# A change to a kernel

A Trainium2 kernel in raw Bass. Each change is traced through the code before it is run; then its result is given, and at the end why.

## The inputs

From the reference program:

~~~python
kernel_name = 'mk_decoder_postln_d1_seqx_r8_bbb4d6'
~~~

The reference program's inputs, by name, type and shape:

~~~text
x: float32 [16, 128, 128]
ctx_1024: float32 [16, 128, 128]
L0_attn_ln_gamma: float32 [128]
L0_attn_ln_beta: float32 [128]
L0_attn_w_qkv: float32 [128, 3072]
L0_attn_w_out: float32 [1024, 128]
L0_attn_b_out: float32 [128]
L0_ffn_gate_w: float32 [128, 8]
L0_ffn_gate_b: float32 [8]
L0_ffn_w1: float32 [8, 128, 512]
L0_ffn_b1: float32 [8, 512]
L0_ffn_w2: float32 [8, 512, 128]
L0_ffn_b2: float32 [8, 128]
L0_ffn_ln_g: float32 [128]
L0_ffn_ln_b: float32 [128]
~~~

## The kernel

This version passes the check below. Parts that the changes do not touch are left out, as marked.

~~~python
import math
from contextlib import ExitStack
import concourse.bass as bass
from concourse import mybir
F32 = mybir.dt.float32
F32R = mybir.dt.float32r
U32 = mybir.dt.uint32
I32 = mybir.dt.int32
ALU = mybir.AluOpType
ACT = mybir.ActivationFunctionType
AX = mybir.AxisListType
B, N, D = 16, 128, 128
H, HD = 16, 64
PAIRS = H // 2
QUADS = H // 4
E, F = 8, 512
FT = F // 128
CHUNK = 512
EPS = 1e-5
INV_TEMP = 1.0 / 0.9
CROSS_SCALE = float(D) ** -0.5
CHUNKS = [0, 2 * CHUNK, CHUNK, 3 * CHUNK, 4 * CHUNK, 5 * CHUNK]
# ... lines 23 to 31 stand in the diff
ALL_TILES = sum(TILES)
STRIDE = [2048, 1024]
ROWS = [E * S for S in STRIDE]
TAKEN = ALL_TILES * SLOTS
W = D + E
FULL = [T // SLOTS for T in TOKENS]
SCATTERED = [32 * (n1 - n0) for n0, n1 in ROUTED]
# ... lines 39 to 46 stand in the diff
def made(count, most):
    return min(count, most)
# ... lines 49 to 51 left out
    def has(self, k):
        return 0 <= self.b + k < B
# ... lines 54 to 58 left out
def after(eng, sem, count):
    if count > 0:
        eng.wait_ge(sem, count)
def decoder_kernel(nc, x, ctx_kv, ln_gamma, ln_beta, w_qkv, w_out, b_out, gate_w, gate_b,
                   w1, b1, w2, b2, ffn_g, ffn_b, rope, masks, route, out):
    with ExitStack() as stack:
        def sb(name, shape, dt=F32):
            return stack.enter_context(nc.sbuf_tensor(name, shape, dt))
        def sem(name):
            return stack.enter_context(nc.semaphore(name))
        x_slots = [nc.dram_tensor(f"x_slots_{g}", (ROWS[g], W), F32, kind="Internal").ap() for g in range(2)]
        y_tokens = nc.dram_tensor("y_tokens", (TAKEN + 2 * B * N, D), F32, kind="Internal").ap()
# ... lines 71 to 88 left out
        iota8 = routes[:, 0:E]
# ... lines 90 to 102 left out
        ffng_bc = sb("ffng_bc", [128, D])
# ... lines 104 to 106 left out
        half = sb("half", [128, 1])
        euler = sb("euler", [128, 1])
# ... lines 109 to 115 left out
        x_all = sb("x_all", [128, B, W])
# ... lines 117 to 140 left out
        y2 = sb("y2", [128, D])
        x2T = sb("x2T", [128, 2, N])
# ... lines 143 to 156 stand in the diff
        tiles_of = sb("tiles_of", [1, E])
# ... lines 158 to 164 left out
        expert_of = [sb(f"expert_of_{g}", [1, TILES[g]], I32) for g in range(2)]
        row_of = [sb(f"row_of_{g}", [1, TILES[g]], I32) for g in range(2)]
# ... lines 167 to 169 left out
        g_sb = sb("g_sb", [128, 2, FT, SLOTS])
# ... lines 171 to 177 stand in the diff
                self.stats = sb(name + "_stats", [128, tiles, 6])
                self.mv = sb(name + "_mv", [128, tiles, 2])
                self.veps = sb(name + "_veps", [128, tiles])
                self.rstd = sb(name + "_rstd", [128, tiles])
                self.s_stats = sem(name + "_stats_made")
                self.s_mv = sem(name + "_moments_made")
# ... lines 184 to 208 stand in the diff
        s_bout = sem("b_out_loaded")
# ... lines 210 to 237 left out
        s_cdots = sem("cross_dots_masked")
# ... lines 239 to 255 left out
        s_biased = sem("x_biased")
# ... lines 257 to 268 stand in the diff
        s_rsteps = [sem(f"row_{c}_steps_done") for c in range(len(ROUTED))]
        s_rows = sem("rows_made")
        s_tsteps = [sem(f"tile_list_{g}_steps_done") for g in range(2)]
        s_tiles = sem("tile_list_made")
        s_scattered = [sem(f"x2_scattered_{c}") for c in range(len(ROUTED))]
# ... lines 274 to 282 left out
        s_paired = [sem(f"pairs_loaded_{k}") for k in range(len(SETS))]
        s_gated = sem("first_expert_gated")
        s_mixed = sem("experts_mixed")
# ... lines 286 to 292 stand in the diff
            return v.rearrange("(a n) -> a n", a=1).to_broadcast([128, v.shape[0]])
        def group_of(u):
            g = 0 if u < TILES[0] else 1
            return g, u - FIRST[g]
        @block.sync
        def _(sp):
            x_t = x.rearrange("b p d -> p b d")
            sp.dma_start(x_all[:, 0:2, 0:D], x_t[:, 0:2, :]).then_inc(s_x[0], 16)
            for c, col in enumerate(CHUNKS):
                sp.dma_start(wqkv_in[c], w_qkv[:, col:col + CHUNK]).then_inc(s_wqkv[c], 16)
# ... lines 303 to 313 left out
            def clear(g, lo, per):
                dst = x_slots[g][lo:lo + 128 * per].rearrange("(p r) d -> p (r d)", p=128)
# ... lines 316 to 340 left out
            def load(u):
# ... lines 342 to 347 left out
                sp.dma_start(x_in[:, n, :], x_slots[g][bass.ds(row, SLOTS), :]).then_inc(s_x_in[n], 16)
                after(sp, s_h, 2 * (u - W_RING) + 2)
                sp.dma_start(w1_in[:, u % W_RING, :], w1.rearrange("e d f -> (e d) f")[bass.ds(e * D, D), :]
                             ).then_inc(s_w1_in[u % W_RING], 16)
            def scattered(tiles):
                for n in range(Y_RING):
                    sp.wait_ge(s_y_out[n], 16 * len(range(n, tiles, Y_RING)))
            def pair(k):
                n0, n1 = SETS[k]
                src = y_tokens[TAKEN + 2 * N * n0:TAKEN + 2 * N * n1].rearrange("(n p j) d -> p n (j d)", p=N, j=2)
# ... lines 358 to 364 stand in the diff
                sp.wait_ge(s_scattered[c], SCATTERED[c])
            for u in range(LEAD):
                load(u)
# ... lines 368 to 388 stand in the diff
            for dst, src in [(ident[:, :], masks[0]), (vec_rows[0:1, :], ln_gamma.rearrange("(a n) -> a n", a=1)),
                             (vec_rows[1:2, :], ln_beta.rearrange("(a n) -> a n", a=1)),
                             (vec_rows[2:2 + E * FT, :], b1.rearrange("e (f p) -> (e f) p", p=128))]:
                act.dma_start(dst, src).then_inc(s_first, 16)
            def wqkv_high(c):
                act.wait_ge(s_wqkv[c], 16)
                act.activation(wqkv_hi[:, c, :], wqkv_in[c], ACT.Copy).then_inc(s_wqkv_hi, 1)
# ... lines 396 to 401 left out
            def gelu(u, which, e):
                act.wait_ge(s_h, 2 * u + which + 1)
                for j in range(2):
                    f = 2 * which + j
                    ins = act.activation(g_sb[:, u % 2, f, :], h_ps[which][:, j * SLOTS:(j + 1) * SLOTS], ACT.Gelu,
# ... lines 407 to 447 left out
            def iteration(t):
# ... lines 449 to 459 left out
                if t.has(2):
                    after(act, s_proj, 6 * (b + 1))
                    for xn in (xn_f, xn_hi):
                        act.activation(xn[:, t.ring(2), :], turn_ps[:, 2 * N:3 * N], ACT.Identity, bias=beta,
                                       scale=gamma).then_inc(s_xn, 1)
# ... lines 465 to 494 left out
                if t.has(-2):
                    act.wait_ge(s_cprobsT, b - 1)
                    act.activation(cprobsT[:, :], turn_ps[:, 0:N], ACT.Copy).then_inc(s_cprobsT_sb, 1)
                if t.has(1):
                    after(act, s_pv, 2 * b)
                    for j in range(2):
                        act.wait_ge(s_proj, 6 * (b + 1) + 5 + j)
                        act.activation(v_sb[:, t.ring(1), j * CHUNK:(j + 1) * CHUNK], proj_ps[j],
# ... lines 503 to 510 stand in the diff
            def wqkv_low(c):
# ... lines 512 to 520 stand in the diff
                g = GROUP_OF[c]
                pool.wait_ge(s_rows, c + 1)
                pool.wait_ge(s_cleared[g], CLEARED)
                pool.indirect_dma_start(out=x_slots[g], out_offset=bass.IndirectOffsetOnAxis(ap=rows[:, j, n:n + 1], axis=0),
                                        in_=x_all[:, n, :], in_offset=None).then_inc(s_scattered[c], 16)
            def rotate(b, c):
# ... lines 527 to 532 left out
                pool.tensor_tensor(o[:, :, 1, :], co[:, :, 1, :], si[:, :, 0, :], ALU.add).then_inc(s_rot, 1)
            def normalise(b, t):
                pool.wait_ge(s_rden, 4 * b + t + 1)
                pool.tensor_tensor(probs[:, t, :, :], probs[:, t, :, :],
                                   rden[:, t, :].unsqueeze(2).to_broadcast([128, 4, N]),
                                   ALU.mult).then_inc(s_probs, 1)
            def shift(c):
                n0, n1 = ROUTED[c]
# ... lines 541 to 546 stand in the diff
                pool.indirect_dma_start(out=y_tokens, out_offset=bass.IndirectOffsetOnAxis(ap=y_to[:, n, :], axis=0),
                                        in_=y_out[:, n, :], in_offset=None).then_inc(s_y_out[n], 16)
# ... lines 549 to 560 stand in the diff
                b = t.b
                if t.has(-1):
                    normalise(b - 1, 3)
                if t.has(-3):
                    norm_2.root(pool, b - 2)
# ... lines 566 to 595 left out
                if t.has(2):
# ... lines 597 to 599 left out
                    pool.tensor_tensor(x_all[:, b + 2, 0:D], x_all[:, b + 2, 0:D], bout_bc[:, :], ALU.add).then_inc(s_biased, 1)
                drain(b, 3)
# ... lines 602 to 624 stand in the diff
            for buf in sums:
                dve.memset(buf[:, 0:PAD, :], 0.0)
            def rope_products(b, c):
                dve.wait_ge(s_proj, 6 * b + c + 1)
                after(dve, s_rot, 4 * b + c - 1)
                p = proj_ps[c % 2].rearrange("p (h j) -> p h j", j=HD)
                for kind, dst in ((COS, rope_cos), (SIN, rope_sin)):
                    table = ropes[:, c % 2, kind, :].unsqueeze(1).to_broadcast([128, CHUNK // HD, HD])
                    ins = dve.tensor_tensor(dst[:, c % 2, :].rearrange("p (h j) -> p h j", j=HD), p, table, ALU.mult)
# ... lines 634 to 638 left out
            def recip(b, t):
                dve.wait_ge(s_exp, 4 * b + t + 1)
                dve.reciprocal(rden[:, t, :], den[:, t, :]).then_inc(s_rden, 1)
# ... lines 642 to 645 left out
            def normed(norm, n, dst, src):
                dve.wait_ge(norm.s_rstd, n)
                return dve.tensor_scalar(dst, src, norm.mv[:, 0, 0:1], norm.rstd[:, 0:1], ALU.subtract, ALU.mult)
# ... lines 649 to 695 stand in the diff
                dve.wait_ge(s_rank, c + 1)
                if COUNTED[c]:
# ... lines 698 to 715 stand in the diff
                dve.wait_ge(s_tsteps[g], 2)
                dve.tensor_reduce(tiles_of[:, :], filled[:, :, 0:K], AX.X, ALU.add).then_inc(s_tsteps[g], 1)
                dve.wait_ge(s_tsteps[g], 3)
                dve.tensor_tensor(ends_p[:, :, :], upto, tiles_of[:, :].unsqueeze(1).to_broadcast([1, E, E]),
# ... lines 720 to 725 stand in the diff
                dve.wait_ge(s_tsteps[g], 6)
                dve.tensor_reduce(tile_e[:, 0:T], past[:, 0:T, :], AX.X, ALU.add)
                dve.tensor_tensor(past_p[:, 0:T, :], past[:, 0:T, :], tiles_of[:, :].unsqueeze(1).to_broadcast([1, T, E]),
                                  ALU.mult).then_inc(s_tsteps[g], 1)
# ... lines 730 to 735 stand in the diff
                dve.wait_ge(s_tsteps[g], 9)
                dve.scalar_tensor_tensor(tile_s[:, 0:T], tile_e[:, 0:T], float(STRIDE[g]), tile_r[:, 0:T], ALU.mult,
# ... lines 738 to 752 stand in the diff
                if t == 0:
# ... lines 754 to 756 left out
                after(dve, s_y_out[n], 16 * (u // Y_RING))
# ... lines 758 to 781 stand in the diff
                dve.wait_ge(s_wqkv_hi, c + 1)
                dve.tensor_tensor(wqkv_lo[:, c, :], wqkv_in[c], wqkv_hi[:, c, :],
                                  ALU.subtract).then_inc(s_wqkv_lo[0], 1)
            def iteration(t):
# ... lines 786 to 792 left out
                if t.has(-3):
                    dve.wait_ge(s_cross, b - 2)
                    dve.wait_ge(s_crden, b - 2)
                    dve.scalar_tensor_tensor(y2[:, :], small_ps, cden[:, 1:2], x1[:, t.ring(-3), :], ALU.mult,
                                             ALU.add).then_inc(s_y2, 1)
                    dve.wait_ge(s_y2, b - 2)
                    norm_2.moments(dve, [y2[:, :]])
# ... lines 800 to 804 left out
                if t.has(0):
# ... lines 806 to 813 stand in the diff
                    recip(b, 1)
                if t.has(-2):
                    dve.wait_ge(s_dots, b - 1)
                    dve.tensor_tensor(cdots[:, :], small_ps, cmask[:, :], ALU.add).then_inc(s_cdots, 1)
                    dve.wait_ge(s_cdots, b - 1)
                    dve.tensor_reduce(cneg[:, 0:1], cdots[:, :], AX.X, ALU.max, negate=True).then_inc(s_cmax, 1)
                    dve.wait_ge(s_cmax, b - 1)
                    dve.tensor_scalar(cneg[:, 1:2], cneg[:, 0:1], CROSS_SCALE, None, ALU.mult).then_inc(s_cneg, 1)
                drain(b, 1)
                if t.has(0):
# ... lines 824 to 831 stand in the diff
                    dve.wait_ge(s_x[0 if b + 3 < 2 else 1], 16)
                    norm_x.moments(dve, [x_all[:, b + 3, 0:D]])
# ... lines 834 to 837 left out
                if t.has(-1):
                    dve.wait_ge(s_attn, b)
                    dve.wait_ge(s_biased, b)
                    dve.tensor_tensor(y1[:, :], small_ps, x_all[:, b - 1, 0:D], ALU.add).then_inc(s_y1, 1)
                    dve.wait_ge(s_y1, b)
                    norm_1.moments(dve, [y1[:, :]])
# ... lines 844 to 851 stand in the diff
                if t.has(-1):
                    normed(norm_1, b, x1[:, t.ring(-1), :], y1[:, :]).then_inc(s_x1, 1)
                if t.has(-2):
                    dve.wait_ge(s_cexp, b - 1)
                    dve.reciprocal(cden[:, 1:2], cden[:, 0:1]).then_inc(s_crden, 1)
# ... lines 857 to 868 left out
                    dve.wait_ge(s_const, CONSTS)
# ... lines 870 to 942 stand in the diff
            pe.transpose(probsT_ps[:, 0:2 + E * FT], vec_rows[:, :], ident[0:2 + E * FT, 0:2 + E * FT]).then_inc(s_vecT, 1)
            def project(b, r, c):
                if c == 0:
                    pe.wait_ge(s_xn_lo, b + 1)
                if c < 2:
                    after(pe, s_v, 2 * b + c - 1)
# ... lines 949 to 960 left out
            def transpose_rot(b, c):
# ... lines 962 to 971 left out
                for p in range(4):
                    ins = pe.transpose(turn_ps[:, p * N:(p + 1) * N], rot[:, c % 2, p * 128:(p + 1) * 128], ident[:, :])
                ins.then_inc(s_rotT, 1)
            def turn_three(t):
# ... lines 976 to 979 left out
                if t.has(-2):
# ... lines 981 to 983 left out
                    ins = pe.transpose(turn_ps[:, N:2 * N], ctx_in[:, t.ring(-2), :], ident[:, :])
                if t.has(2):
                    pe.wait_ge(s_xc, b + 3)
                    ins = pe.transpose(turn_ps[:, 2 * N:3 * N], xc[:, t.ring(2), :], ident[:, :])
                ins.then_inc(s_turned, 1)
            def scores(b, r, t):
                pe.wait_ge(s_rotT_sb, 4 * b + (2 if t < 2 else 4))
                after(pe, s_exp, 4 * b + t - 1)
                for j in range(4):
                    pair, side = head_of(t, j)
                    rows_ = slice(HD * side, HD * side + HD)
                    ins = pe.matmul(score_ps[t % 2][:, j * N:(j + 1) * N], rotT[rows_, r, 0, pair, :],
                                    rotT[rows_, r, 1, pair, :], start=True, stop=True)
                ins.then_inc(s_scores, 1)
            def transpose_probs(b, t):
                pe.wait_ge(s_probs, 4 * b + t + 1)
                after(pe, s_probsT_sb, 4 * b + t)
                for j in range(4):
                    ins = pe.transpose(probsT_ps[:, j * N:(j + 1) * N], probs[:, t, j, :], ident[:, :])
                ins.then_inc(s_probsT, 1)
            def values(b, r, o):
# ... lines 1005 to 1007 left out
                for j in range(8):
                    quad = 2 * o + j % 2
                    pair, side = head_of(quad, j // 2)
                    h = 2 * pair + side
                    ins = pe.matmul(pv_ps[HD * side:HD * side + HD, (j // 2) * N:(j // 2 + 1) * N],
# ... lines 1013 to 1022 left out
            def ranks(c):
                n0, n1 = ROUTED[c]
                k = n1 - n0
                at, count, steps = SUMS[c]
                summed = sums[steps % 2]
                pe.wait_ge(s_summed, c + 1)
                before = summed[:, at - 1:at - 1 + k, :].rearrange("p n e -> p (n e)")
                for j in range(2):
                    chosen = hot[:, j, n0:n1, :].rearrange("p n e -> p (n e)")
                    pe.matmul(rank_ps[:, 0:k * E], earlier[:, :], chosen, start=(j == 0), stop=False)
                ins = pe.matmul(rank_ps[:, 0:k * E], ones[:, :], before, start=False, stop=True)
                if COUNTED[c]:
                    ins = pe.matmul(count_ps, ones[:, :], summed[:, PAD + count - 1, :], start=True, stop=True)
                ins.then_inc(s_rank, 1)
# ... lines 1037 to 1041 left out
            def hidden(u, which):
# ... lines 1043 to 1047 left out
                for j in range(2):
                    f = 2 * which + j
                    ins = pe.matmul(h_ps[which][:, j * SLOTS:(j + 1) * SLOTS], w1_in[:, n, f * 128:(f + 1) * 128],
                                    xT[:, u % 3, :], start=True, stop=True)
                ins.then_inc(s_h, 1)
            def expert_out(u, which, e):
# ... lines 1054 to 1058 left out
                for j in range(2):
                    f = 2 * which + j
                    ins = pe.matmul(oe_ps[u % 2], g_sb[:, u % 2, f, :], w2_sb[:, bass.ds(e * F + f * D, D)],
# ... lines 1062 to 1091 left out
            def iteration(t):
# ... lines 1093 to 1136 left out
                if t.has(-1):
                    pe.wait_ge(s_heads, 2 * b)
# ... lines 1139 to 1150 stand in the diff
                    turned_copied(b)
                    pe.transpose(turn_ps[:, 0:N], x_all[:, b - 3, 0:D], ident[:, :]).then_inc(s_x2T, 1)
# ... lines 1153 to 1160 left out
                if t.has(-2):
                    pe.wait_ge(s_cexp, b - 1)
                    after(pe, s_rotT_sb, made(4 * (b + 1) + 2, 4 * B))
                    after(pe, s_x2T_sb, b - 2)
# ... lines 1165 to 1168 left out
            turns(iteration)
# ... lines 1170 to 1196 stand in the diff
def shape_constants():
# ... lines 1198 to 1231 left out
~~~

## The check

Each version is built for the chip and then run in the instruction-level simulator with its race detector on. The run must end, and the outputs must be finite and agree with the reference within bounds. A version can fail by a data race, a semaphore race, a deadlock, NaN or inf, wrong values, a read of memory that it has not written, or a refusal by the build. The simulator fills memory that was never written with NaN and refuses most reads of bytes that still belong to an earlier tile. The race detector takes semaphore waits and drains, with what follows from them, as order. Queue order serves between TensorE's matmuls and transposes, except in the row-tile case below; on another engine it does not order a compute instruction's write after an earlier compute instruction's read, whatever the distance. It also counts as data races, when nothing orders them, two engines on one PSUM bank and 32-partition quadrant, reads included; two matmuls from different row tiles of one tiling mode into one bank and quadrant; and two Pool instructions in which different Q7 cores both read or both write the same 16 partitions, the cores being counted from each operand's start partition. A wait on an engine's compute instruction covers its earlier compute instructions. Most reads of SBUF or PSUM bytes last written under another tensor's name are refused, padding included.

## Change 1, to the kernel above

~~~diff
--- before.py
+++ after.py
@@ -23,9 +23,10 @@
 ROPE_CHUNKS = 4
 COS, SIN = 0, 1
 SLOTS = 128
-GROUPS = [(0, 11), (11, B)]
-ROUTED = [(0, 5), (5, 8), (8, 11), (11, B)]
-GROUP_OF = [0, 0, 0, 1]
+GROUPS = [(0, 10), (10, B)]
+ROUTED = [(0, 5), (5, 8), (8, 10), (10, 13), (13, B)]
+GROUP_OF = [0, 0, 0, 1, 1]
+LAST_PART = [2, 4]
 TOKENS = [N * (n1 - n0) for n0, n1 in GROUPS]
 TILES = [(2 * T - E) // SLOTS + E for T in TOKENS]
 FIRST = [0, TILES[0]]
@@ -39,8 +40,10 @@
 RING, LEAD = 8, 4
 W_RING = 6
 Y_RING = 6
-SETS = [(0, 4), (4, 8), (8, 11), (11, 14), (14, B)]
-WIDE = 4
+WIDE = 2
+SETS = [(n, n + WIDE) for n in range(0, B, WIDE)]
+FIRST_SETS = GROUPS[0][1] // WIDE
+Z_RING = 3
 PAD = 8
 def head_of(t, j):
     return 4 * (t // 2) + j, t % 2
@@ -143,14 +146,12 @@
         logits = sb("logits", [128, B, E])
         top = sb("top", [128, B, 8])
         top_at = sb("top_at", [128, B, 8], U32)
-        top_atf = sb("top_atf", [128, 2, B])
         pair_g = sb("pair_g", [128, 4, B])
         hot = sb("hot", [128, 2, B, E])
         sums = [sb(f"sums_{n}", [128, 2 * PAD, E]) for n in range(2)]
         carried = sb("carried", [128, E])
         row_e = sb("row_e", [128, 8, E])
         row_p = sb("row_p", [128, 2, 8, E])
-        row_f = sb("row_f", [128, 2, 8])
         rows = sb("rows", [128, 2, B], U32)
         counts = sb("counts", [1, E])
         filled = sb("filled", [1, E, 12])
@@ -171,7 +172,7 @@
         y_out = sb("y_out", [128, Y_RING, D])
         y_to = sb("y_to", [128, Y_RING, 1], U32)
         y_pair = sb("y_pair", [128, B, 2, D])
-        z, z1, z2 = (sb(name, [128, 2, WIDE, D]) for name in ("z", "z1", "z2"))
+        z, z1, z2 = (sb(name, [128, Z_RING, WIDE, D]) for name in ("z", "z1", "z2"))
         res = sb("res", [128, B, D])
         class Norm:
             def __init__(self, name, tiles=1):
@@ -184,25 +185,24 @@
                 self.s_veps = sem(name + "_veps_made")
                 self.s_rstd = sem(name + "_rstd_made")
                 self.tiles_done = 0
-            def moments(self, dve, tiles):
+            def moments(self, dve, tiles, at=0):
                 k = len(tiles)
                 self.tiles_done += k
                 for t, tile in enumerate(tiles):
-                    dve.bn_stats(self.stats[:, t, :], tile).then_inc(self.s_stats, 1)
+                    dve.bn_stats(self.stats[:, at + t, :], tile).then_inc(self.s_stats, 1)
                 dve.wait_ge(self.s_stats, self.tiles_done)
                 dve.memset(hold[:, :], 0.0)
                 for t in range(k):
-                    dve.bn_aggr(self.mv[:, t, :], self.stats[:, t, :]).then_inc(self.s_mv, 1)
+                    dve.bn_aggr(self.mv[:, at + t, :], self.stats[:, at + t, :]).then_inc(self.s_mv, 1)
                 dve.wait_ge(self.s_mv, self.tiles_done)
-                dve.tensor_scalar(self.veps[:, 0:k], self.mv[:, 0:k, 1], EPS, None,
+                dve.tensor_scalar(self.veps[:, at:at + k], self.mv[:, at:at + k, 1], EPS, None,
                                   ALU.add).then_inc(self.s_veps, 1)
-            def root(self, pool, n, k=1):
+            def root(self, pool, n, k=1, at=0):
                 pool.wait_ge(self.s_veps, n)
-                pool.tensor_tensor(self.rstd[:, 0:k], self.veps[:, 0:k], half[:, :].to_broadcast([128, k]),
+                pool.tensor_tensor(self.rstd[:, at:at + k], self.veps[:, at:at + k], half[:, :].to_broadcast([128, k]),
                                    ALU.pow).then_inc(self.s_rstd, 1)
         norm_x, norm_1, norm_2 = Norm("norm_x"), Norm("norm_1"), Norm("norm_2")
-        norm_f, norm_3 = Norm("norm_f", WIDE), Norm("norm_3", WIDE)
-        last_f, last_3 = Norm("last_f", WIDE), Norm("last_3", WIDE)
+        norm_f, norm_3 = Norm("norm_f", Z_RING * WIDE), Norm("norm_3", Z_RING * WIDE)
         s_x = [sem("x_first_loaded"), sem("x_rest_loaded")]
         s_first = sem("ident_and_vectors_loaded")
         s_rope = sem("rope_tables_loaded")
@@ -257,12 +257,11 @@
         s_xn_lo = sem("xn_lo_made")
         s_logits = sem("logits_made")
         s_logits_sb = sem("logits_copied")
-        s_scaled = sem("logits_scaled")
         s_top = sem("largest_found")
         s_where = sem("largest_experts_found")
         s_diff = sem("logit_difference_made")
         s_gexp = sem("gate_exp_made")
-        s_gsteps = [sem(f"gating_{c}_steps_done") for c in range(len(ROUTED))]
+        s_gsteps = [sem(f"gating_{g}_steps_done") for g in range(2)]
         s_choice = [sem(f"choice_{c}_steps_done") for c in range(len(ROUTED))]
         s_summed = sem("earlier_batches_summed")
         s_rank = sem("ranks_made")
@@ -286,7 +285,8 @@
         s_shifted = sem("residual_shifted")
         s_z = sem("ffn_scaled")
         s_y3 = sem("ffn_residual_added")
-        s_res = sem("final_normalised")
+        s_res = sem("final_normalised_by_VectorE")
+        s_res_pool = sem("final_normalised_by_GpSimd")
         s_out = sem("out_stored")
         block = stack.enter_context(nc.Block())
         def bcast(v):
@@ -358,7 +358,10 @@
                 sp.dma_start(y_pair[:, n0:n1, :, :].rearrange("p n j d -> p n (j d)"), src).then_inc(s_paired[k], 16)
             def store(k):
                 n0, n1 = SETS[k]
-                sp.wait_ge(s_res, k + 1)
+                if k < FIRST_SETS:
+                    sp.wait_ge(s_res, k + 1)
+                else:
+                    sp.wait_ge(s_res_pool, k - FIRST_SETS + 1)
                 sp.dma_start(out[n0:n1].rearrange("b p d -> p b d"), res[:, n0:n1, :]).then_inc(s_out, 16)
             sp.wait_ge(s_tiles, 1)
             for c in range(3):
@@ -368,21 +371,20 @@
             for u in range(LEAD, ALL_TILES):
                 if u == FIRST[1]:
                     sp.wait_ge(s_tiles, 2)
-                    sp.wait_ge(s_scattered[3], SCATTERED[3])
+                    for c in (3, 4):
+                        sp.wait_ge(s_scattered[c], SCATTERED[c])
                 load(u)
-                if u == FIRST[1] + LEAD + 1:
+                if u == PAIRS_AFTER:
                     scattered(TILES[0])
-                    pair(0)
-                    pair(1)
-                    pair(2)
-            store(0)
-            store(1)
-            store(2)
+                if PAIRS_AFTER <= u < PAIRS_AFTER + FIRST_SETS:
+                    pair(u - PAIRS_AFTER)
+            for k in range(FIRST_SETS - 1):
+                store(k)
             scattered(ALL_TILES)
-            pair(3)
-            pair(4)
-            store(3)
-            store(4)
+            for k in range(FIRST_SETS, len(SETS)):
+                pair(k)
+            for k in range(FIRST_SETS - 1, len(SETS)):
+                store(k)
             sp.wait_ge(s_out, 16 * len(SETS))
         @block.scalar
         def _(act):
@@ -503,8 +505,22 @@
                                        ACT.Copy).then_inc(s_v, 1)
                 drain(b, 3)
             turns(iteration)
+            def gate_first(k):
+                n0, n1 = SETS[k]
+                act.wait_ge(s_gsteps[0 if k < FIRST_SETS else 1], 3)
+                act.wait_ge(s_paired[k], 16)
+                after(act, s_z, k - Z_RING + 1)
+                for n in range(n0, n1):
+                    ins = act.activation(z[:, k % Z_RING, n - n0, :], y_pair[:, n, 0, :], ACT.Copy,
+                                         scale=pair_g[:, 2, n:n + 1])
+                ins.then_inc(s_gated, 1)
             for u in range(EARLY_TILES, ALL_TILES):
                 tile(u)
+                for k in MIX_AT:
+                    if u == MIX_AT[k]:
+                        gate_first(k)
+            for k in range(FIRST_SETS, len(SETS)):
+                gate_first(k)
         @block.gpsimd
         def _(pool):
             pool.wait_ge(s_half, 1)
@@ -512,9 +528,9 @@
                 pool.wait_ge(s_wqkv_hi, c + 1)
                 pool.tensor_tensor(wqkv_lo[:, c, :], wqkv_in[c], wqkv_hi[:, c, :],
                                    ALU.subtract).then_inc(s_wqkv_lo[1], 1)
-            def gate_exp(c):
-                pool.wait_ge(s_diff, c + 1)
-                n0, n1 = ROUTED[c]
+            def gate_exp(g):
+                pool.wait_ge(s_diff, g + 1)
+                n0, n1 = GROUPS[g]
                 pool.tensor_tensor(pair_g[:, 1, n0:n1], euler[:, :].to_broadcast([128, n1 - n0]), pair_g[:, 0, n0:n1],
                                    ALU.pow).then_inc(s_gexp, 1)
             def scatter(c, n, j):
@@ -541,6 +557,13 @@
                 pool.wait_ge(s_scattered[c], SCATTERED[c])
                 pool.tensor_tensor(x_all[:, n0:n1, 0:D], x_all[:, n0:n1, 0:D],
                                    ffnb_bc[:, :].unsqueeze(1).to_broadcast([128, n1 - n0, D]), ALU.add).then_inc(s_shifted, 1)
+            def last_norm(k):
+                n0, n1 = SETS[k]
+                at = k % Z_RING * WIDE
+                for i in range(n1 - n0):
+                    ins = pool.tensor_scalar(res[:, n0 + i, :], z2[:, k % Z_RING, i, :], norm_3.mv[:, at + i, 0:1],
+                                             norm_3.rstd[:, at + i:at + i + 1], ALU.subtract, ALU.mult)
+                ins.then_inc(s_res_pool, 1)
             def send(u):
                 n = u % Y_RING
                 pool.wait_ge(s_y, u + 1)
@@ -549,12 +572,11 @@
             def drain(b, slot):
                 for c, n, j in SCATTER_AT.get((b, slot), []):
                     scatter(c, n, j)
-                if (b, slot) in ((9, 3), (12, 3)):
-                    gate_exp(RANKED.index(b))
                 if (b, slot) == (B, 0):
-                    gate_exp(2)
                     for c in range(3):
                         shift(c)
+                if (b, slot) == (B, 2):
+                    gate_exp(0)
                 for u in EARLY.get((b, slot), []):
                     send(u)
             def iteration(t):
@@ -602,23 +624,32 @@
             turns(iteration)
             for u in range(EARLY_TILES, ALL_TILES):
                 send(u)
-                if u == LATE + 2:
-                    gate_exp(3)
-                if LATE + 4 <= u < LATE + 4 + 2 * (B - ROUTED[3][0]):
-                    i = u - LATE - 4
-                    scatter(3, ROUTED[3][0] + i // 2, i % 2)
+                if LATE + 3 <= u < LATE + 3 + B - ROUTED[4][0]:
+                    n = ROUTED[4][0] + u - LATE - 3
+                    scatter(4, n, 0)
+                    scatter(4, n, 1)
+                if u == LATE + 6:
+                    gate_exp(1)
                 if u == SHIFT_AT:
                     shift(3)
-                for k in range(3):
+                if u == SHIFT_AT + 2:
+                    shift(4)
+                for k in MIX_AT:
                     if u == MIX_AT[k] + 1:
-                        norm_f.root(pool, k + 1, SETS[k][1] - SETS[k][0])
+                        norm_f.root(pool, k + 1, WIDE, k % Z_RING * WIDE)
                     if u == MIX_AT[k] + 2:
-                        norm_3.root(pool, k + 1, SETS[k][1] - SETS[k][0])
-            for norm in (norm_f, last_f, norm_3, last_3):
-                norm.root(pool, 4 if norm in (norm_f, norm_3) else 1, SETS[3][1] - SETS[3][0] if norm in (norm_f, norm_3) else SETS[4][1] - SETS[4][0])
+                        norm_3.root(pool, k + 1, WIDE, k % Z_RING * WIDE)
+            k = FIRST_SETS - 1
+            norm_f.root(pool, k + 1, WIDE, k % Z_RING * WIDE)
+            norm_3.root(pool, k + 1, WIDE, k % Z_RING * WIDE)
+            for k in range(FIRST_SETS, len(SETS)):
+                norm_f.root(pool, k + 1, WIDE, k % Z_RING * WIDE)
+            for k in range(FIRST_SETS, len(SETS)):
+                norm_3.root(pool, k + 1, WIDE, k % Z_RING * WIDE)
+                last_norm(k)
         @block.vector
         def _(dve):
-            dve.memset(euler[:, :], math.e)
+            dve.memset(euler[:, :], math.exp(INV_TEMP))
             dve.memset(half[:, :], -0.5).then_inc(s_half, 1)
             dve.memset(zeros[:, :], 0.0).then_inc(s_zeros, 1)
             dve.memset(ones[:, :], 1.0)
@@ -649,47 +680,42 @@
             def logits_copy(n):
                 dve.wait_ge(s_logits, n + 1)
                 dve.tensor_tensor(logits[:, n, :], logits_ps, gateb_bc[:, :], ALU.add).then_inc(s_logits_sb, 1)
-            def scale_logits(n):
+            def find_largest(n):
                 dve.wait_ge(s_logits_sb, n + 1)
-                dve.tensor_scalar(logits[:, n, :], logits[:, n, :], INV_TEMP, None, ALU.mult).then_inc(s_scaled, 1)
-            def find_largest(n):
-                dve.wait_ge(s_scaled, n + 1)
                 dve.max(top[:, n, :], logits[:, n, :]).then_inc(s_top, 1)
             def find_experts(n):
                 dve.wait_ge(s_top, n + 1)
                 dve.max_index(top_at[:, n, :], top[:, n, :], logits[:, n, :]).then_inc(s_where, 1)
-            def choose(c):
+            def mark_experts(c):
+                n0, n1 = ROUTED[c]
+                full = [128, 2, n1 - n0, E]
+                dve.wait_ge(s_where, n1)
+                dve.tensor_tensor(hot[:, :, n0:n1, :], iota8.unsqueeze(1).unsqueeze(1).to_broadcast(full),
+                                  top_at[:, n0:n1, 0:2].rearrange("p n j -> p j n").unsqueeze(3).to_broadcast(full),
+                                  ALU.is_equal).then_inc(s_choice[c], 1)
+            def add_marks(c):
                 n0, n1 = ROUTED[c]
                 k = n1 - n0
-                dve.wait_ge(s_where, n1)
-                dve.tensor_tensor(pair_g[:, 0, n0:n1], top[:, n0:n1, 1], top[:, n0:n1, 0], ALU.subtract).then_inc(s_diff, 1)
-                dve.tensor_copy(top_atf[:, :, n0:n1], top_at[:, n0:n1, 0:2].rearrange("p n j -> p j n")).then_inc(s_choice[c], 1)
+                at, count, steps = SUMS[c]
                 dve.wait_ge(s_choice[c], 1)
-                full = [128, 2, k, E]
-                dve.tensor_tensor(hot[:, :, n0:n1, :], iota8.unsqueeze(1).unsqueeze(1).to_broadcast(full),
-                                  top_atf[:, :, n0:n1].unsqueeze(3).to_broadcast(full), ALU.is_equal).then_inc(s_choice[c], 1)
-                dve.wait_ge(s_choice[c], 2)
                 dve.tensor_tensor(x_all[:, n0:n1, D:W], hot[:, 1, n0:n1, :],
                                   token_row[:, n0:n1].unsqueeze(2).to_broadcast([128, k, E]), ALU.add)
-                at, count, steps = SUMS[c]
                 if at > PAD:
-                    dve.wait_ge(s_choice[c - 1], 3 + SUMS[c - 1][2])
+                    dve.wait_ge(s_choice[c - 1], 2 + SUMS[c - 1][2])
                     dve.tensor_copy(sums[0][:, PAD, :], carried[:, :])
                 dve.tensor_tensor(sums[0][:, at:at + k, :], hot[:, 0, n0:n1, :], hot[:, 1, n0:n1, :],
                                   ALU.add).then_inc(s_choice[c], 1)
-                dve.wait_ge(s_choice[c], 3)
-                for s in range(steps):
-                    src, dst = sums[s % 2], sums[(s + 1) % 2]
-                    lo, hi, back = PAD, PAD + count, 1 << s
-                    ins = dve.tensor_tensor(dst[:, lo:hi, :], src[:, lo:hi, :], src[:, lo - back:hi - back, :], ALU.add)
-                    if s < steps - 1:
-                        ins.then_inc(s_choice[c], 1)
-                        dve.wait_ge(s_choice[c], 4 + s)
-                    else:
-                        ins.then_inc(s_summed, 1)
-                if not COUNTED[c]:
-                    dve.wait_ge(s_summed, c + 1)
-                    dve.tensor_copy(carried[:, :], sums[steps % 2][:, PAD + count - 1, :]).then_inc(s_choice[c], 1)
+            def sum_step(c, step):
+                at, count, steps = SUMS[c]
+                src, dst = sums[step % 2], sums[(step + 1) % 2]
+                lo, hi, back = PAD, PAD + count, 1 << step
+                dve.wait_ge(s_choice[c], 2 + step)
+                ins = dve.tensor_tensor(dst[:, lo:hi, :], src[:, lo:hi, :], src[:, lo - back:hi - back, :], ALU.add)
+                ins.then_inc(s_choice[c] if step < steps - 1 else s_summed, 1)
+            def carry_sum(c):
+                at, count, steps = SUMS[c]
+                dve.wait_ge(s_summed, c + 1)
+                dve.tensor_copy(carried[:, :], sums[steps % 2][:, PAD + count - 1, :]).then_inc(s_choice[c], 1)
             def take_ranks(c):
                 n0, n1 = ROUTED[c]
                 k = n1 - n0
@@ -698,18 +724,18 @@
                     dve.tensor_copy(counts[:, :], count_ps[0:1, :]).then_inc(s_tsteps[GROUP_OF[c]], 1)
                 dve.tensor_tensor(row_e[:, 0:k, :], rank_ps[:, 0:k * E].rearrange("p (n e) -> p n e", e=E),
                                   first_row[GROUP_OF[c]].unsqueeze(1).to_broadcast([128, k, E]), ALU.add).then_inc(s_rsteps[c], 1)
-            def make_rows(c):
+            def pick_rows(c):
                 n0, n1 = ROUTED[c]
                 k = n1 - n0
                 dve.wait_ge(s_rsteps[c], 1)
                 dve.tensor_tensor(row_p[:, :, 0:k, :], hot[:, :, n0:n1, :],
                                   row_e[:, 0:k, :].unsqueeze(1).to_broadcast([128, 2, k, E]), ALU.mult).then_inc(s_rsteps[c], 1)
+            def make_rows(c):
+                n0, n1 = ROUTED[c]
                 dve.wait_ge(s_rsteps[c], 2)
-                dve.tensor_reduce(row_f[:, :, 0:k], row_p[:, :, 0:k, :], AX.X, ALU.add).then_inc(s_rsteps[c], 1)
-                dve.wait_ge(s_rsteps[c], 3)
-                dve.tensor_copy(rows[:, :, n0:n1], row_f[:, :, 0:k]).then_inc(s_rows, 1)
-            def list_tiles(g):
-                T, K = TILES[g], FULL[g]
+                dve.tensor_reduce(rows[:, :, n0:n1], row_p[:, :, 0:n1 - n0, :], AX.X, ALU.add).then_inc(s_rows, 1)
+            def count_tiles(g):
+                K = FULL[g]
                 dve.wait_ge(s_tsteps[g], 1)
                 dve.tensor_tensor(filled[:, :, 0:K], counts[:, :].unsqueeze(2).to_broadcast([1, E, K]),
                                   fills[:, 0:K].unsqueeze(1).to_broadcast([1, E, K]), ALU.is_gt).then_inc(s_tsteps[g], 1)
@@ -720,6 +746,8 @@
                                   ALU.mult).then_inc(s_tsteps[g], 1)
                 dve.wait_ge(s_tsteps[g], 4)
                 dve.tensor_reduce(ends[:, :], ends_p[:, :, :], AX.X, ALU.add).then_inc(s_tsteps[g], 1)
+            def place_tiles(g):
+                T = TILES[g]
                 dve.wait_ge(s_tsteps[g], 5)
                 dve.tensor_tensor(past[:, 0:T, :], tile_no[:, 0:T].unsqueeze(2).to_broadcast([1, T, E]),
                                   ends[:, :].unsqueeze(1).to_broadcast([1, T, E]), ALU.is_ge).then_inc(s_tsteps[g], 1)
@@ -730,6 +758,8 @@
                 dve.wait_ge(s_tsteps[g], 7)
                 dve.tensor_reduce(tile_s[:, 0:T], past_p[:, 0:T, :], AX.X, ALU.add).then_inc(s_tsteps[g], 1)
                 dve.tensor_scalar(expert_of[g][:, :], tile_e[:, 0:T], float(E - 1), None, ALU.min)
+            def list_tiles(g):
+                T = TILES[g]
                 dve.wait_ge(s_tsteps[g], 8)
                 dve.scalar_tensor_tensor(tile_r[:, 0:T], tile_s[:, 0:T], -float(SLOTS), tile_row[:, 0:T], ALU.mult,
                                          ALU.add).then_inc(s_tsteps[g], 1)
@@ -738,15 +768,19 @@
                                          ALU.add).then_inc(s_tsteps[g], 1)
                 dve.wait_ge(s_tsteps[g], 10)
                 dve.tensor_scalar(row_of[g][:, :], tile_s[:, 0:T], float(ROWS[g] - SLOTS), None, ALU.min).then_inc(s_tiles, 1)
-            def gate_pair(c):
-                n0, n1 = ROUTED[c]
-                dve.wait_ge(s_gexp, c + 1)
+            def gate_difference(g):
+                n0, n1 = GROUPS[g]
+                dve.wait_ge(s_top, n1)
+                dve.tensor_tensor(pair_g[:, 0, n0:n1], top[:, n0:n1, 1], top[:, n0:n1, 0], ALU.subtract).then_inc(s_diff, 1)
+            def gate_pair(g):
+                n0, n1 = GROUPS[g]
+                dve.wait_ge(s_gexp, g + 1)
                 d, e, g0, g1 = (pair_g[:, j, n0:n1] for j in range(4))
-                dve.tensor_scalar(d, e, 1.0, None, ALU.add).then_inc(s_gsteps[c], 1)
-                dve.wait_ge(s_gsteps[c], 1)
-                dve.reciprocal(g0, d).then_inc(s_gsteps[c], 1)
-                dve.wait_ge(s_gsteps[c], 2)
-                dve.tensor_tensor(g1, e, g0, ALU.mult).then_inc(s_gsteps[c], 1)
+                dve.tensor_scalar(d, e, 1.0, None, ALU.add).then_inc(s_gsteps[g], 1)
+                dve.wait_ge(s_gsteps[g], 1)
+                dve.reciprocal(g0, d).then_inc(s_gsteps[g], 1)
+                dve.wait_ge(s_gsteps[g], 2)
+                dve.tensor_tensor(g1, e, g0, ALU.mult).then_inc(s_gsteps[g], 1)
             def tile(u):
                 g, t = group_of(u)
                 n = u % Y_RING
@@ -758,24 +792,33 @@
                 dve.tensor_tensor(y_to[:, n, :], x_in[:, u % RING, bass.ds(e + D, 1)], taken_row[:, u:u + 1], ALU.max)
                 dve.tensor_tensor(y_out[:, n, :], oe_ps[u % 2], b2_bc[:, bass.ds(e * D, D)], ALU.add).then_inc(s_y, 1)
             def drain(b, slot):
-                if (b, slot) in ((9, 0), (12, 0)):
-                    choose(RANKED.index(b))
-                if (b, slot) == (14, 0):
-                    scale_logits(10)
-                    find_largest(10)
-                    find_experts(10)
-                if (b, slot) == (14, 1):
-                    choose(2)
-                if b in RANKED and slot == 2:
-                    take_ranks(RANKED.index(b))
-                if b in RANKED and slot == 3:
-                    make_rows(RANKED.index(b))
-                if (b, slot) in ((10, 1), (13, 1)):
-                    gate_pair((b - 10) // 3)
+                for c, first in enumerate(CHOSEN):
+                    if (b, slot) == (first, 2):
+                        mark_experts(c)
+                    if (b, slot) == (first, 3):
+                        add_marks(c)
+                    if (b, slot) == (first + 1, 0):
+                        sum_step(c, 0)
+                    if (b, slot) == (first + 1, 1):
+                        for step in range(1, SUMS[c][2]):
+                            sum_step(c, step)
+                    if (b, slot) == (first + 1, 2):
+                        if not COUNTED[c]:
+                            carry_sum(c)
+                        take_ranks(c)
+                    if (b, slot) == (first + 1, 3):
+                        pick_rows(c)
+                        if c == LAST_PART[0]:
+                            count_tiles(0)
+                        make_rows(c)
                 if (b, slot) == (15, 0):
+                    place_tiles(0)
+                if (b, slot) == (15, 1):
                     list_tiles(0)
-                if (b, slot) == (16, 3):
-                    gate_pair(2)
+                if (b, slot) == (B, 1):
+                    gate_difference(0)
+                if (b, slot) == (B + 1, 0):
+                    gate_pair(0)
                 for u in EARLY.get((b, slot), []):
                     tile(u)
             def wqkv_low(c):
@@ -806,8 +849,8 @@
                     row_max(b, 1)
                 if t.has(-3):
                     normed(norm_2, b - 2, x_all[:, b - 3, 0:D], y2[:, :]).then_inc(s_x2, 1)
-                if t.has(-4) and b != 14:
-                    scale_logits(b - 4)
+                if t.has(-4):
+                    find_largest(b - 4)
                 if t.has(1):
                     rope_products(b + 1, 1)
                 if t.has(0):
@@ -824,8 +867,8 @@
                     row_max(b, 2)
                 if t.has(-1):
                     heads_copy(b - 1, t.ring(-1), 1)
-                if t.has(-4) and b != 14:
-                    find_largest(b - 4)
+                if t.has(-4):
+                    find_experts(b - 4)
                 if t.has(1):
                     rope_products(b + 1, 2)
                 if t.has(3):
@@ -844,8 +887,6 @@
                 drain(b, 2)
                 if t.has(0):
                     row_max(b, 3)
-                if t.has(-4) and b != 14:
-                    find_experts(b - 4)
                 if t.has(3):
                     after(dve, s_turned, b + 2)
                     normed(norm_x, b + 4, xc[:, t.ring(3), :], x_all[:, b + 3, 0:D]).then_inc(s_xc, 1)
@@ -870,73 +911,85 @@
             turns(iteration)
             def mix(k):
                 n0, n1 = SETS[k]
-                dve.wait_ge(s_paired[k], 16)
-                for n in range(n0, n1):
-                    ins = dve.tensor_scalar(z[:, k % 2, n - n0, :], y_pair[:, n, 0, :], pair_g[:, 2, n:n + 1], None, ALU.mult)
-                ins.then_inc(s_gated, 1)
                 dve.wait_ge(s_gated, k + 1)
                 for n in range(n0, n1):
-                    ins = dve.scalar_tensor_tensor(z[:, k % 2, n - n0, :], y_pair[:, n, 1, :], pair_g[:, 3, n:n + 1], z[:, k % 2, n - n0, :],
-                                                   ALU.mult, ALU.add)
+                    cell = z[:, k % Z_RING, n - n0, :]
+                    ins = dve.scalar_tensor_tensor(cell, y_pair[:, n, 1, :], pair_g[:, 3, n:n + 1], cell, ALU.mult, ALU.add)
                 ins.then_inc(s_mixed, 1)
-            def centre(k, norm):
+            def centre(k):
+                at = k % Z_RING * WIDE
+                dve.wait_ge(s_mixed, k + 1)
+                norm_f.moments(dve, [z[:, k % Z_RING, i, :] for i in range(WIDE)], at)
+                for i in range(WIDE):
+                    ins = dve.scalar_tensor_tensor(z1[:, k % Z_RING, i, :], z[:, k % Z_RING, i, :],
+                                                   norm_f.mv[:, at + i, 0:1], ffng_bc[:, :], ALU.subtract, ALU.mult)
+                ins.then_inc(s_z, 1)
+            def add_residual(k):
                 n0, n1 = SETS[k]
-                dve.wait_ge(s_mixed, k + 1)
-                norm.moments(dve, [z[:, k % 2, i, :] for i in range(n1 - n0)])
-                for i in range(n1 - n0):
-                    ins = dve.scalar_tensor_tensor(z1[:, k % 2, i, :], z[:, k % 2, i, :], norm.mv[:, i, 0:1], ffng_bc[:, :],
-                                                   ALU.subtract, ALU.mult)
-                ins.then_inc(s_z, 1)
-            def add_residual(k, norm, m, norm2):
-                n0, n1 = SETS[k]
-                dve.wait_ge(norm.s_rstd, m)
-                dve.wait_ge(s_shifted, len(ROUTED))
+                at = k % Z_RING * WIDE
+                dve.wait_ge(norm_f.s_rstd, k + 1)
+                dve.wait_ge(s_shifted, 3 if k < FIRST_SETS else len(ROUTED))
                 dve.wait_ge(s_z, k + 1)
-                for i in range(n1 - n0):
-                    ins = dve.scalar_tensor_tensor(z2[:, k % 2, i, :], z1[:, k % 2, i, :], norm.rstd[:, i:i + 1], x_all[:, n0 + i, 0:D],
-                                                   ALU.mult, ALU.add)
+                if k - Z_RING >= FIRST_SETS:
+                    dve.wait_ge(s_res_pool, k - Z_RING - FIRST_SETS + 1)
+                for i in range(WIDE):
+                    ins = dve.scalar_tensor_tensor(z2[:, k % Z_RING, i, :], z1[:, k % Z_RING, i, :],
+                                                   norm_f.rstd[:, at + i:at + i + 1], x_all[:, n0 + i, 0:D], ALU.mult, ALU.add)
                 ins.then_inc(s_y3, 1)
                 dve.wait_ge(s_y3, k + 1)
-                norm2.moments(dve, [z2[:, k % 2, i, :] for i in range(n1 - n0)])
-            def last_norm(k, norm, m):
+                norm_3.moments(dve, [z2[:, k % Z_RING, i, :] for i in range(WIDE)], at)
+            def last_norm(k):
                 n0, n1 = SETS[k]
-                dve.wait_ge(norm.s_rstd, m)
-                for i in range(n1 - n0):
-                    ins = dve.tensor_scalar(res[:, n0 + i, :], z2[:, k % 2, i, :], norm.mv[:, i, 0:1], norm.rstd[:, i:i + 1],
-                                            ALU.subtract, ALU.mult)
+                at = k % Z_RING * WIDE
+                dve.wait_ge(norm_3.s_rstd, k + 1)
+                for i in range(WIDE):
+                    ins = dve.tensor_scalar(res[:, n0 + i, :], z2[:, k % Z_RING, i, :], norm_3.mv[:, at + i, 0:1],
+                                            norm_3.rstd[:, at + i:at + i + 1], ALU.subtract, ALU.mult)
                 ins.then_inc(s_res, 1)
             for u in range(EARLY_TILES, ALL_TILES):
                 tile(u)
                 if u == LATE:
                     logits_copy(B - 1)
-                    scale_logits(B - 1)
                     find_largest(B - 1)
+                    find_experts(B - 1)
                 if u == LATE + 1:
-                    find_experts(B - 1)
-                    choose(3)
+                    mark_experts(4)
+                    add_marks(4)
+                    for step in range(SUMS[4][2]):
+                        sum_step(4, step)
+                if u == LATE + 2:
+                    take_ranks(4)
+                    pick_rows(4)
+                    make_rows(4)
                 if u == LATE + 3:
-                    take_ranks(3)
-                    make_rows(3)
+                    count_tiles(1)
                 if u == LATE + 4:
+                    place_tiles(1)
+                if u == LATE + 5:
                     list_tiles(1)
-                    gate_pair(3)
-                for k in range(3):
+                    gate_difference(1)
+                if u == LATE + 8:
+                    gate_pair(1)
+                for k in MIX_AT:
+                    if u == MIX_AT[k] + 3:
+                        last_norm(k)
                     if u == MIX_AT[k]:
                         mix(k)
                     if u == MIX_AT[k] + 1:
-                        centre(k, norm_f)
+                        centre(k)
                     if u == MIX_AT[k] + 2:
-                        add_residual(k, norm_f, k + 1, norm_3)
-                    if u == MIX_AT[k] + 3:
-                        last_norm(k, norm_3, k + 1)
-            mix(3)
-            centre(3, norm_f)
-            mix(4)
-            centre(4, last_f)
-            add_residual(3, norm_f, 4, norm_3)
-            add_residual(4, last_f, 1, last_3)
-            last_norm(3, norm_3, 4)
-            last_norm(4, last_3, 1)
+                        add_residual(k)
+            k = FIRST_SETS - 1
+            mix(k)
+            centre(k)
+            add_residual(k)
+            last_norm(k)
+            for k in range(FIRST_SETS, len(SETS)):
+                mix(k)
+            for k in range(FIRST_SETS, len(SETS)):
+                centre(k)
+            for k in range(FIRST_SETS, len(SETS)):
+                add_residual(k)
         @block.tensor
         def _(pe):
             pe.wait_ge(s_first, 16 * 4)
@@ -1139,12 +1192,15 @@
                     after(pe, s_cdots, b - 1)
                     if b == 1:
                         pe.wait_ge(s_const, CONSTS)
-                    if b in RANKED:
+                    if b in RANKED[0:3]:
                         ranks(RANKED.index(b))
                     for p in range(PAIRS):
                         ins = pe.matmul(small_ps, headsT[:, t.ring(-1), p, :], wout[:, p, :], start=(p == 0),
                                         stop=(p == PAIRS - 1))
                     ins.then_inc(s_attn, 1)
+                if b == RANKED[3]:
+                    pe.wait_ge(s_cdots, B)
+                    ranks(3)
                 if t.has(-3):
                     pe.wait_ge(s_x2, b - 2)
                     after(pe, s_rotT_sb, made(4 * (b + 1) + 1, 4 * B))
@@ -1170,27 +1226,30 @@
             for u in range(EARLY_TILES, ALL_TILES):
                 tile(u)
                 if u == LATE + 2:
-                    ranks(3)
+                    ranks(4)
 VECTOR_LOWS, POOL_LOWS = [0, 2, 3], [1, 4, 5]
 CONSTS = 16 * 9
 CLEARED = 16 * (E + 1)
 ROUTE_COLS = 162 + B + ALL_TILES
-SUMS = [(PAD, 5, 3), (PAD + 1, 4, 2), (PAD + 1, 4, 2), (PAD, 5, 3)]
+SUMS = [(PAD, 5, 3), (PAD + 1, 4, 2), (PAD + 1, 3, 2), (PAD, 3, 2), (PAD + 1, 4, 2)]
 BEGIN = (B, 0)
 EARLY = {(B, 1): [0], (B, 2): [1, 2], (B, 3): [3], (B + 1, 0): [4], (B + 1, 1): [5], (B + 1, 2): [6], (B + 1, 3): [7],
          (B + 2, 0): [8], (B + 2, 1): [9], (B + 2, 2): [10], (B + 2, 3): [11]}
 EARLY_TILES = 12
 LATE = 12
+CHOSEN = [n1 + 3 for n0, n1 in ROUTED[0:4]]
+RANKED = [first + 1 for first in CHOSEN]
 SCATTER_AT = {(10, 0): [(0, 0, 0)], (10, 1): [(0, 0, 1)], (10, 2): [(0, 1, 0)], (10, 3): [(0, 1, 1)],
               (11, 0): [(0, 2, 0)], (11, 1): [(0, 2, 1)], (11, 2): [(0, 3, 0)], (11, 3): [(0, 3, 1)],
-              (12, 1): [(0, 4, 0)], (12, 2): [(0, 4, 1)],
+              (12, 0): [(0, 4, 0)], (12, 1): [(0, 4, 1)],
               (13, 0): [(1, 5, 0)], (13, 1): [(1, 5, 1)], (13, 2): [(1, 6, 0)], (13, 3): [(1, 6, 1)],
-              (14, 1): [(1, 7, 0)], (14, 2): [(1, 7, 1)],
-              (15, 0): [(2, 8, 0), (2, 8, 1)], (15, 1): [(2, 9, 0), (2, 9, 1)], (15, 2): [(2, 10, 0), (2, 10, 1)]}
-RANKED = [9, 12, 14]
-COUNTED = [False, False, True, True]
+              (14, 0): [(1, 7, 0)], (14, 1): [(1, 7, 1)],
+              (15, 0): [(2, 8, 0), (2, 8, 1)], (15, 1): [(2, 9, 0), (2, 9, 1)],
+              (17, 3): [(3, 10, 0), (3, 10, 1)], (18, 0): [(3, 11, 0), (3, 11, 1)], (18, 1): [(3, 12, 0), (3, 12, 1)]}
+COUNTED = [False, False, True, False, True]
 SHIFT_AT = 27
-MIX_AT = [33, 36, 40]
+PAIRS_AFTER = 37
+MIX_AT = {0: 33, 1: 36, 2: 39, 3: 42}
 _INS = ['x', 'ctx_1024', 'L0_attn_ln_gamma', 'L0_attn_ln_beta', 'L0_attn_w_qkv', 'L0_attn_w_out', 'L0_attn_b_out',
         'L0_ffn_gate_w', 'L0_ffn_gate_b', 'L0_ffn_w1', 'L0_ffn_b1', 'L0_ffn_w2', 'L0_ffn_b2', 'L0_ffn_ln_g',
         'L0_ffn_ln_b']
~~~

### Trace

1. Hunks in order.
- GROUPS, ROUTED, GROUP_OF: five parts, group split at 10. By the formula, TILES = [27, 19], ALL_TILES 46, FIRST[1] = 27, FULL = [10, 6].
- WIDE 2, eight SETS of two batches, FIRST_SETS = 5, Z_RING 3. `top_atf` and `row_f` are gone; z, z1, z2 have three slots.
- Norm gains `at`. last_f and last_3 are merged into norm_f and norm_3, with 6 tiles each.
- s_scaled is gone, s_gsteps is per group, s_res_pool is new.
- SP: store waits, scatter waits for c 3 and 4, pairs after load(37)..load(41).
- ACT: new `gate_first`, taking the first product from DVE.
- Pool: gate_exp per group, scatters 3 and 4, shifts, roots, last_norm for k 5..7.
- DVE: euler, routing split into steps, mix/centre/add_residual/last_norm.
- PE: ranks(3) at b = 17, ranks(4) at u = 14.
- Tables: SUMS, CHOSEN, RANKED, SCATTER_AT, COUNTED, PAIRS_AFTER, MIX_AT = {0..3}.

2. Does dropping the logit scaling alter values? The order of logits is unchanged by a positive factor. The gate was e^(diff/0.9); now `euler` is exp(1/0.9) raised to the unscaled difference, the same number.

3. Are the experts known when marked? CHOSEN = [8, 11, 13, 16]. find_experts(b-4) is issued before drain 2, giving s_where 5 at b=8, 8 at 11, 10 at 13, 13 at 16. Each equals the n1 awaited. `top_at` is U32 against an fp32 iota; the Trainium skill says integer operands are converted to fp32, and indices 0..7 are exact.

4. Prefix sums, c=0: mark gives s_choice 1, add gives 2, step 0 gives 3, step 1 gives 4, step 2 gives s_summed 1, carry gives 5. add_marks(1) awaits 2+3 = 5, the carry. c=3: at=PAD, two steps, carry gives 4; add_marks(4) awaits 4. The window rows 7.. below PAD are zero from the memset. c=4 has carried plus three batches, four rows, two steps. Counts agree.

5. ranks order: PE at b=9 waits `s_heads, 2*b`, which comes from heads_copy after DVE's drain 1, where the last sum step is issued. So s_summed cannot block PE there. At b=17 `pe.wait_ge(s_cdots, B)` asks for 16, made by DVE's has(-2) block in that iteration. Whether later PE writes share rank_ps's bank with take_ranks(3) depends on lines left out.

6. Reduce into `rows` directly: values lie below 16384, exact in fp32, and U32 is a 4-byte dtype. row_p is rewritten three iterations later, and many DVE self-waits (s_cmax, s_y1) lie between, covering the earlier read. The builder's view of an integer sum is not shown.

7. Scatters: c=2 has four DMAs, 64 = 32*2. c=3 and c=4 have six each, 96 = 32*3. s_rows 4 comes at (17,3) on DVE; s_rows 5 at u=14, and Pool scatters 4 at u = 15, 16, 17. load(27) needs list_tiles(1) at DVE u=17, which uses tiles loaded before. No cycle there.

8. Pairs against ACT: gate_first(0) runs after ACT tile(33) and needs pair(0), after load(37), whose printed weight-ring wait is s_h >= 2*31+2 = 64, that is tile 31. Tile 31 precedes the block. pairs 1..4 follow load(38)..load(41). On the printed lines this progresses.

9. Who gates each set? The ACT loop reads `for k in MIX_AT: if u == MIX_AT[k]: gate_first(k)`, so k = 0, 1, 2, 3 at u = 33, 36, 39, 42. Then `for k in range(FIRST_SETS, len(SETS)): gate_first(k)` gives k = 5, 6, 7. With FIRST_SETS = 5, k = 4 is in neither. No other block writes z[..., first product]; DVE's old tensor_scalar was removed. ACT issues seven s_gated increments.

10. DVE asks for eight. After its tile loop, `k = FIRST_SETS - 1` is 4, and mix(4) does `dve.wait_ge(s_gated, 5)`. s_gated is 4 after set 3. gate_first(5) waits s_gsteps[1] >= 3, s_paired[5] >= 16 and s_z >= 3, all reachable: centre(0..3) give s_z 4, and SP issues pair(5) after scattered(ALL_TILES). It writes slot 2 and makes s_gated 5. So mix(4) is released by another set's gating.

11. What mix(4) touches: batches 8 and 9, slot 4 % 3 = 1. z slot 1 still holds set 1's mixture, finite but wrong. It also reads `y_pair[:, 8:10, 1, :]`, written by SP's pair(4) with `.then_inc(s_paired[4], 16)`. The removed lines of mix held `dve.wait_ge(s_paired[k], 16)`; that wait moved into gate_first, which never runs for 4. Is there another route? gate_first(5) waits only s_paired[5]. SP's pair(5) follows pair(4) on one queue; the Trainium skill says that DMAs on one engine or queue need not complete in order, and whether the full count of `s_paired[5]` also shows that pair(4) has landed is not settled here. So DVE's read has no wait on that DMA's own semaphore before it.

12. Continuation: centre(4) makes s_z 5. gate_first(6) needs s_z 4, gate_first(7) needs 5; s_gated reaches 7. mix(5) takes 6, mix(6) takes 7. mix(7) awaits 8, which nobody increments. DVE stops there, then Pool's norm_f.root(7), SP's last stores. This is a certain hang, later in the program.

13. Remaining places. z WAR in gate_first: s_z k-2 covers centre(k-3). In add_residual, s_res_pool is asked only for k-3 >= 5, never reached for k <= 7. Slots of z2 for k = 5..7 follow DVE's last_norm of 2..4, with own waits between. `norm_3.mv` indices reach at = 4 with two tiles, inside 6. No further fault.

14. Ranking: the missing gate_first(4) is the root. The first consequence met is mix(4) reading y_pair of batches 8 and 9 without s_paired[4]. The hang at mix(7) comes after it. Forecast: the race detector reports at mix(4); if the race were let pass, a hang would follow.

Verdict before the run: it fails with a data race (chance of passing: 3 in 100).

### Result

The version was refused by the build.

~~~text
ValueError: Not accumulating in float32! This might be a precision bug. Fix or silence `with nc.allow_low_precision(reason=...):`
  line 61, in turns: iteration(Turn(b))
  line 900, in iteration: drain(b, 3)
  line 813, in drain: make_rows(c)
  line 736, in make_rows: dve.tensor_reduce(rows[:, :, n0:n1], row_p[:, :, 0:n1 - n0, :], AX.X, ALU.add).then_inc(s_rows, 1)
~~~

## Trying a fix

Line 736, reached through lines 61, 900 and 813, makes `tensor_reduce` add straight into `rows`, which is U32; the build wants a float32 accumulator. The change set this off by removing `row_f` and its copy. A repair can sum in F32 and convert afterwards; `allow_low_precision` would only silence the check. The other printed sums that the change touches are not aimed at `rows`. Two later faults are mended too. Steps 9 to 12 found that `gate_first(4)` is never issued: `MIX_AT` ends at 3 and the tail starts at `FIRST_SETS`, 5. GpSimd's `last_norm` also reads `norm_3.rstd` straight after `root` writes it on the same engine, with no wait; the check counts only waits and drains as order there.

~~~diff
--- before.py
+++ after.py
@@ -153,4 +153,5 @@
         row_e = sb("row_e", [128, 8, E])
         row_p = sb("row_p", [128, 2, 8, E])
+        row_f = sb("row_f", [128, 2, 8])
         rows = sb("rows", [128, 2, B], U32)
         counts = sb("counts", [1, E])
@@ -520,5 +521,5 @@
                     if u == MIX_AT[k]:
                         gate_first(k)
-            for k in range(FIRST_SETS, len(SETS)):
+            for k in range(FIRST_SETS - 1, len(SETS)):
                 gate_first(k)
         @block.gpsimd
@@ -561,4 +562,5 @@
                 n0, n1 = SETS[k]
                 at = k % Z_RING * WIDE
+                pool.wait_ge(norm_3.s_rstd, k + 1)
                 for i in range(n1 - n0):
                     ins = pool.tensor_scalar(res[:, n0 + i, :], z2[:, k % Z_RING, i, :], norm_3.mv[:, at + i, 0:1],
@@ -734,5 +736,7 @@
                 n0, n1 = ROUTED[c]
                 dve.wait_ge(s_rsteps[c], 2)
-                dve.tensor_reduce(rows[:, :, n0:n1], row_p[:, :, 0:n1 - n0, :], AX.X, ALU.add).then_inc(s_rows, 1)
+                dve.tensor_reduce(row_f[:, :, 0:n1 - n0], row_p[:, :, 0:n1 - n0, :], AX.X, ALU.add).then_inc(s_rsteps[c], 1)
+                dve.wait_ge(s_rsteps[c], 3)
+                dve.tensor_copy(rows[:, :, n0:n1], row_f[:, :, 0:n1 - n0]).then_inc(s_rows, 1)
             def count_tiles(g):
                 K = FULL[g]
~~~

The sum now lands in F32, and `s_rsteps[c]` reaches 3 before the copy into `rows`. `row_f` takes 64 bytes per partition, while `z`, `z1` and `z2` shrank. With set 4 gated, `s_gated` reaches 8, so `mix(7)` can start. `norm_3.s_rstd` counts one root per set, so the new wait is met. The main risk is a bank shared by `rank_ps` around `ranks(3)`, which depends on lines left out. Chance of passing: 66 in 100.

The patched version passed the check.

The run confirms that the refusal is gone and that the patched version passes the check; it was not run on a chip. The patch cures the fault, and gives up only the direct sum into `rows`. No run tested the `gate_first` hunk or the wait in `last_norm` alone, so no run shows either to be necessary. The forecast's bank risk was a guess at left-out lines, and the check reported nothing there.

## Why change 1 failed

The rule comes from the message: an add reduction must write float32 unless low precision is declared. Before the change two instructions kept to it: the sum went to a float32 tile, and a separate copy converted the finished sum to U32. Whether the direct sum would have lost precision was not run; with one-hot products and row numbers below 16384 it would likely be exact.

On a chip. The build refuses this version, so no program exists and nothing reaches a chip.

The trace in hindsight. Step 6 went wrong. It reached the deciding line, argued exactness and the 4-byte width of U32, and closed with "The builder's view of an integer sum is not shown". The check's own list names "a refusal by the build" as a way to fail, and the removed lines showed the sum landing in a float32 tile first. Numerical exactness does not answer a check on the output type. The step's "three iterations later" is also inexact, since `RANKED` is [9, 12, 14, 17] and parts 1 and 2 lie two iterations apart.

Step 13's "No further fault" was too quick: it passed over the unwaited read of `norm_3.rstd` in Pool's `last_norm`. The patched version adds the wait. That the check would have reported the read as a race is likely, not run.

Steps 9 to 12 describe a further fault that the code supports, though no run showed its hang, since the build comes before it. Step 12 names the wrong stop for Pool: DVE mixes sets 5 to 7 before `centre(5)`, so Pool would already wait in `norm_f.root` for k = 5, not 7. Step 14 and the verdict took the missing `gate_first(4)` for the root and forecast a data race; the version was refused at the line of step 6, before any run.

To carry over. When a change gives an add `tensor_reduce` another output, for instance by folding in a conversion copy, look up the declared dtype of that output. The builder refuses a non-float32 result even where the sum would be exact, unless low precision is declared.
